# A change to a kernel

A Trainium2 kernel in raw Bass. Each change is traced through the code before it is run; then its result is given, and at the end why.

## The reference

~~~python
import numpy as np
import jax
import jax.numpy as jnp
def _softmax(x, axis=-1):
    return jax.nn.softmax(x, axis=axis)
def _gelu(x):
    return jax.nn.gelu(x, approximate=True)
def _silu(x):
    return jax.nn.silu(x)
def _sigmoid(x):
    return jax.nn.sigmoid(x)
def _layernorm(x, axis=-1, eps=1e-05):
    m = jnp.mean(x, axis=axis, keepdims=True)
    v = jnp.var(x, axis=axis, keepdims=True)
    return (x - m) / jnp.sqrt(v + eps)
def _scatter_add(tgt, idx, src, axis=0):
    return tgt.at[idx].add(src)
def _segment_sum(src, seg, n):
    return jax.ops.segment_sum(src, seg, n)
kernel_name = 'mk_adj_preln_d1_adj_r2_ef0f2d'
def setup_inputs(seed: int=0):
    np.random.seed(seed)
    _w = jnp.asarray
    def _rec_inputs():
        import jax
        import jax.numpy as jnp
        _gk = jax.random.key(seed)
        x = -0.0005207 + 1.001 * jax.random.normal(jax.random.fold_in(_gk, 1), (8192, 128), jnp.float32)
        _w = (1.0 + jnp.arange(8192, dtype=jnp.float32)) ** (-0.5)
        _w = _w / _w.mean()
        _pij = jnp.clip(0.000244141 * _w[:, None] * _w[None, :], 0.0, 1.0)
        _a = jax.random.uniform(jax.random.fold_in(_gk, 2), (8192, 8192)) < _pij
        _a = jnp.logical_or(_a, jnp.eye(8192, dtype=bool))
        _af = _a.astype(jnp.float32)
        _af = _af * jax.random.uniform(jax.random.fold_in(_gk, 3), (8192, 8192), jnp.float32, 0.05, 1)
        adj = _af
        return (x, adj)
    x, adj = _rec_inputs()
    def _L0_gnn_setup():
        import jax, jax.numpy as jnp
        import numpy as np
        ALPHA = 0.1
        N, F = (8192, 128)
        key = jax.random.key(seed)
        k1, k2, k3 = jax.random.split(key, 3)
        x = jax.random.normal(k1, (N, F), dtype=jnp.float32)
        adj = jax.random.uniform(k2, (N, N), dtype=jnp.float32)
        h = jax.random.normal(k3, (N, F), dtype=jnp.float32)
        return {'x': x, 'adj': adj, 'h': h}
    _L0_gnn_all = _L0_gnn_setup()
    _L0_gnn_in = {k: v for k, v in _L0_gnn_all.items() if k in ('h',)}
    del _L0_gnn_all
    return {'x': x, 'adj': adj, 'L0_gnn_h': _L0_gnn_in['h']}
def reference(x, adj, L0_gnn_h):
    import jax
    import jax.numpy as jnp
    def _L0_gnn_ref(x, adj, h):
        import jax, jax.numpy as jnp
        import numpy as np
        ALPHA = 0.1
        N, F = (8192, 128)
        return (1.0 - ALPHA) * (adj @ x) + ALPHA * h
    h = jnp.maximum(_layernorm(x, axis=-1), 0.0)
    x = x + _L0_gnn_ref(h, adj, L0_gnn_h)
    return x
_drawn_inputs = setup_inputs
def setup_inputs(seed=0):
    import zlib
    import numpy as np
    out = dict(_drawn_inputs(seed))
    spreads = {}
    factors = {}
    for name, (base, spread) in spreads.items():
        noise = np.random.default_rng([zlib.crc32(name.encode()), seed]).standard_normal(out[name].shape)
        drawn = base * np.exp(spread * noise) if base else spread * noise
        out[name] = jnp.asarray(drawn.astype(out[name].dtype))
    for name, factor in factors.items():
        out[name] = (out[name] * factor).astype(out[name].dtype)
    return out
~~~

## The kernel

This version passes the check below.

~~~python
from contextlib import ExitStack
import concourse.bass as bass
from concourse import mybir
F32 = mybir.dt.float32
F32R = mybir.dt.float32r
ALU = mybir.AluOpType
ACT = mybir.ActivationFunctionType
ALPHA = 0.1
EPS = 1e-05
P = 128
BM = 512
TILES_U = 4
SPLIT = (3, 2)
TILES_G = TILES_U * len(SPLIT)
SPLIT_G = sum(SPLIT)
LAST_SPLIT = 1
FIRST = 10
LAST = 15
RING = 8
EARLY = 4
SLOTS = 2
HALF = 4096.0
BELOW = 1.0 - 2.0 ** -13
def gnn_layer(nc, adj_t, x_t, h_t, out_t):
    GROUPS, F = x_t.shape[0], x_t.shape[1]
    BLOCKS, UNITS = adj_t.shape[0], adj_t.shape[1]
    KT = GROUPS * TILES_G
    BT = BM // P
    LAPS = UNITS // RING
    assert F == P and UNITS * TILES_U == KT and BLOCKS * BT == KT and UNITS % RING == 0 and UNITS % len(SPLIT) == 0
    PARTS = [SPLIT[u % len(SPLIT)] for u in range(UNITS)]
    PART0 = [sum(PARTS[:u]) for u in range(UNITS)]
    NSPLIT = PARTS[:-1] + [LAST_SPLIT]
    assert FIRST % SLOTS == 0
    def split_units(i, u):
        return i * UNITS + (u - FIRST)
    with ExitStack() as ctx:
        def sb(name, shape, dt=F32):
            return ctx.enter_context(nc.sbuf_tensor(name, shape, dt))
        def sem(name):
            return ctx.enter_context(nc.semaphore(name))
        x_sb = sb("x_sb", [P, KT, P])
        plain_h = sb("plain_h", [P, KT - sum(PARTS), F])
        h1_sb = sb("h1_sb", [P, sum(PARTS), F], F32R)
        h2_sb = sb("h2_sb", [P, sum(PARTS), F], F32R)
        e_sb = sb("e_sb", [P, sum(PARTS), F], F32R)
        adj_sb = sb("adj_sb", [P, RING, TILES_U, BM])
        early_h = sb("early_h", [P, EARLY * SPLIT_G, F])
        a1_sb = sb("a1_sb", [P, SLOTS, max(SPLIT), BM], F32R)
        a2_sb = sb("a2_sb", [P, SLOTS, max(SPLIT), BM], F32R)
        d_sb = sb("d_sb", [P, SLOTS, max(SPLIT), BM], F32R)
        base_sb = sb("base_sb", [P, BM])
        identity = sb("identity", [P, P])
        small_sb = sb("small_sb", [P, BM])
        out_sb = sb("out_sb", [P, BM])
        stats = sb("stats", [P, TILES_G, 6])
        mean2 = sb("mean2", [P, TILES_G])
        shift = sb("shift", [P, TILES_G])
        gap = sb("gap", [P, TILES_G])
        gap2 = sb("gap2", [P, TILES_G])
        spread = sb("spread", [P, TILES_G])
        within = sb("within", [P, TILES_G])
        var = sb("var", [P, TILES_G])
        std = sb("std", [P, TILES_G])
        rough = sb("rough", [P, TILES_G])
        square = sb("square", [P, TILES_G])
        error = sb("error", [P, TILES_G])
        rstd = sb("rstd", [P, TILES_G])
        large = ctx.enter_context(nc.psum_tensor("large", [P, BM], F32))
        small = ctx.enter_context(nc.psum_tensor("small", [P, BM], F32))
        rows = ctx.enter_context(nc.psum_tensor("rows", [P, 2 * TILES_G, F], F32))
        x_loaded = [sem(f"x_loaded{g}") for g in range(GROUPS)]
        end_loaded = sem("end_loaded")
        adj_loaded = [sem(f"adj_loaded{j}") for j in range(RING)]
        rows_ready = sem("rows_ready")
        cleared = sem("cleared")
        identity_ready = sem("identity_ready")
        base_loaded = sem("base_loaded")
        unit_used = sem("unit_used")
        ln_step = sem("ln_step")
        var_ready = sem("var_ready")
        std_ready = sem("std_ready")
        rstd_ready = sem("rstd_ready")
        scale_ready = sem("scale_ready")
        h_ready = sem("h_ready")
        h1_ready = sem("h1_ready")
        e_ready = sem("e_ready")
        h_split = sem("h_split")
        a1_ready = sem("a1_ready")
        a2_ready = sem("a2_ready")
        d_ready = sem("d_ready")
        a1_free = sem("a1_free")
        small_ready = sem("small_ready")
        small_copied = sem("small_copied")
        large_copied = sem("large_copied")
        base_summed = sem("base_summed")
        partly_summed = sem("partly_summed")
        out_ready = sem("out_ready")
        stored = sem("stored")
        block = ctx.enter_context(nc.Block())
        @block.sync
        def _(sp):
            def load_x(g):
                sp.dma_start(x_sb[:, g * TILES_G:(g + 1) * TILES_G, :], x_t[g]).then_inc(x_loaded[g], 16)
            def load_unit(i, u):
                sp.dma_start(adj_sb[:, u % RING, :, :], adj_t[i, u]).then_inc(adj_loaded[u % RING], 16)
            def load_base(i):
                sp.dma_start(base_sb[:, :], h_t[i]).then_inc(base_loaded, 16)
            x_ahead = {0: [1], 1: [2, 3], 2: [4], 3: [5], 4: [6], 5: [7]}
            load_x(0)
            for u in range(UNITS):
                if u >= RING:
                    sp.wait_ge(unit_used, u - RING + 1)
                load_unit(0, u)
                for g in x_ahead.get(u, []):
                    load_x(g)
            load_base(0)
            def load_block_unit(i, u):
                sp.wait_ge(unit_used, i * UNITS + (u - RING + 1))
                load_unit(i, u)
                if u == RING + 4:
                    sp.wait_ge(out_ready, i)
                    load_base(i)
            with sp.Fori(1, BLOCKS - 1) as i:
                for u in range(UNITS):
                    load_block_unit(i, u)
            for u in range(UNITS - 1):
                load_block_unit(BLOCKS - 1, u)
            sp.wait_ge(unit_used, BLOCKS * UNITS - RING)
            half = TILES_U // 2
            for at, loaded in ((0, adj_loaded[(UNITS - 1) % RING]), (half, end_loaded)):
                sp.dma_start(adj_sb[:, (UNITS - 1) % RING, at:at + half, :],
                             adj_t[BLOCKS - 1, UNITS - 1, :, at:at + half, :]).then_inc(loaded, 16)
        @block.gpsimd
        def _(pool):
            nc.gpsimd.memset(identity[:, :], 0.0).then_inc(cleared, 1)
            pool.wait_ge(cleared, 1)
            nc.gpsimd.affine_select(out=identity[:, :], in_=identity[:, :], compare_op=ALU.not_equal, fill=1.0,
                                    base=0, pattern=[[-1, P]], channel_multiplier=1).then_inc(identity_ready, 1)
            for g in range(GROUPS):
                pool.wait_ge(e_ready, g + 1)
                part = e_sb[:, g * SPLIT_G:(g + 1) * SPLIT_G, :]
                nc.gpsimd.tensor_scalar(part, part.bitcast(F32), HALF, 1.0, ALU.mult, ALU.mult).then_inc(h_split, 1)
        @block.tensor
        def _(pe):
            def turn(g):
                pe.wait_ge(x_loaded[g], 16)
                if g >= 2:
                    pe.wait_ge(h_ready, g - 1)
                for k in range(TILES_G):
                    mm = nc.tensor.transpose(rows[:, g % 2 * TILES_G + k, :], x_sb[:, g * TILES_G + k, :],
                                             identity[:, :])
                mm.then_inc(rows_ready, 1)
            def stationary(u, k):
                if k >= PARTS[u]:
                    return plain_h[:, u * TILES_U - PART0[u] + k - PARTS[u], :]
                return early_h[:, PART0[u] % (EARLY * SPLIT_G) + k, :]
            def split_products(i, u, first, last):
                s, n, count = u % SLOTS, NSPLIT[u], split_units(i, u) + 1
                if first and not isinstance(i, int):
                    pe.wait_ge(small_copied, i)
                pe.wait_ge(a1_ready, count)
                for k in range(n):
                    nc.tensor.matmul(small[:, :], h1_sb[:, PART0[u] + k, :], a1_sb[:, s, k, :],
                                     start=(first and k == 0), stop=False)
                pe.wait_ge(a2_ready, count)
                for k in range(n):
                    mm = nc.tensor.matmul(small[:, :], h2_sb[:, PART0[u] + k, :], a2_sb[:, s, k, :],
                                          start=False, stop=(last and k == n - 1))
                if last:
                    mm.then_inc(small_ready, 1)
                if first and not isinstance(i, int):
                    pe.wait_ge(large_copied, i)
                pe.wait_ge(d_ready, count)
                for k in range(n):
                    mm = nc.tensor.matmul(large[:, :], e_sb[:, PART0[u] + k, :], d_sb[:, s, k, :],
                                          start=(u == 0 and k == 0), stop=False)
                    if k == 0:
                        mm.then_inc(a1_free, 1)
                return mm
            def plain_products(i, u, k0, k1=TILES_U):
                for k in range(k0, k1):
                    mm = nc.tensor.matmul(large[:, :], stationary(u, k), adj_sb[:, u % RING, k, :],
                                          start=(u == 0 and k == 0), stop=(u == UNITS - 1 and k == TILES_U - 1))
                return mm
            def mixed_unit(i, u, first, last):
                loaded = (adj_loaded[u % RING], i * (16 * LAPS) + 16 * (u // RING + 1))
                if first or last:
                    split_products(i, u, first, last)
                    pe.wait_ge(*loaded)
                    mm = plain_products(i, u, NSPLIT[u])
                else:
                    pe.wait_ge(*loaded)
                    plain_products(i, u, NSPLIT[u])
                    mm = split_products(i, u, first, last)
                mm.then_inc(unit_used, 1)
            pe.wait_ge(identity_ready, 1)
            turn(0)
            turn(1)
            for u in range(UNITS):
                if 2 <= u + 1 < GROUPS:
                    turn(u + 1)
                if u % len(SPLIT) == 0:
                    pe.wait_ge(h_ready, u // len(SPLIT) + 1)
                if u < FIRST:
                    pe.wait_ge(adj_loaded[u % RING], 16 * (u // RING + 1))
                    plain_products(0, u, 0).then_inc(unit_used, 1)
                else:
                    if u % len(SPLIT) == 0:
                        pe.wait_ge(h_split, u // len(SPLIT) + 1)
                    mixed_unit(0, u, u == FIRST, u == UNITS - 1)
            with pe.Fori(1, BLOCKS - 1) as i:
                for u in range(UNITS):
                    mixed_unit(i, u, u == 0, u == UNITS - 1)
            pe.wait_ge(small_copied, BLOCKS - 1)
            pe.wait_ge(large_copied, BLOCKS - 1)
            for u in range(LAST):
                mixed_unit(BLOCKS - 1, u, u == 0, u == LAST - 1)
            for u in range(LAST, UNITS):
                pe.wait_ge(adj_loaded[u % RING], (BLOCKS - 1) * (16 * LAPS) + 16 * (u // RING + 1))
                if u < UNITS - 1:
                    plain_products(BLOCKS - 1, u, 0).then_inc(unit_used, 1)
            plain_products(BLOCKS - 1, UNITS - 1, 0, TILES_U // 2)
            pe.wait_ge(end_loaded, 16)
            plain_products(BLOCKS - 1, UNITS - 1, TILES_U // 2).then_inc(unit_used, 1)
        @block.scalar
        def _(act):
            def deviation(g):
                act.wait_ge(var_ready, g + 1)
                nc.scalar.activation(std[:, :], var[:, :], ACT.Sqrt).then_inc(std_ready, 1)
            def normalise(g):
                act.wait_ge(scale_ready, g + 1)
                for k in range(TILES_G):
                    j, t = k // TILES_U, k % TILES_U
                    if t < SPLIT[j]:
                        tile = early_h[:, bass.ds(g % EARLY * SPLIT_G + sum(SPLIT[:j]) + t, 1), :]
                    else:
                        at = j * TILES_U - sum(SPLIT[:j + 1]) + t
                        tile = plain_h[:, bass.ds(g * (TILES_G - SPLIT_G) + at, 1), :]
                    last = nc.scalar.activation(tile, rows[:, bass.ds(g % 2 * TILES_G + k, 1), :], ACT.Relu,
                                                scale=rstd[:, k:k + 1], bias=shift[:, k:k + 1])
                last.then_inc(h_ready, 1)
            def leading_h(g):
                act.wait_ge(h_ready, g + 1)
                nc.scalar.activation(h1_sb[:, bass.ds(g * SPLIT_G, SPLIT_G), :],
                                     early_h[:, bass.ds(g % EARLY * SPLIT_G, SPLIT_G), :], ACT.Copy,
                                     scale=BELOW / HALF).then_inc(h1_ready, 1)
            deviation(0)
            normalise(0)
            with act.Fori(1, EARLY) as g:
                deviation(g)
                leading_h(g - 1)
                normalise(g)
            with act.Fori(EARLY, GROUPS) as g:
                deviation(g)
                leading_h(g - 1)
                act.wait_ge(unit_used, (g - EARLY + 1) * len(SPLIT))
                normalise(g)
            leading_h(GROUPS - 1)
            def copy_small(i):
                act.wait_ge(small_ready, i)
                nc.scalar.activation(small_sb[:, :], small[:, :], ACT.Copy,
                                     scale=(1.0 - ALPHA) * (HALF + 1.0)).then_inc(small_copied, 1)
            def copy_large(i):
                act.wait_ge(unit_used, i * UNITS)
                nc.scalar.activation(out_sb[:, :], large[:, :], ACT.Copy,
                                     scale=1.0 - ALPHA).then_inc(large_copied, 1)
            def store(i):
                act.wait_ge(out_ready, i)
                act.dma_start(out_t[i - 1], out_sb[:, :]).then_inc(stored, 16)
            def leading_part(i, u):
                s, n = u % SLOTS, NSPLIT[u]
                act.wait_ge(adj_loaded[u % RING], i * (16 * LAPS) + 16 * (u // RING + 1))
                act.wait_ge(a1_free, split_units(i, u) + 1)
                nc.scalar.activation(a1_sb[:, s, 0:n, :], adj_sb[:, u % RING, 0:n, :],
                                     ACT.Copy, scale=BELOW).then_inc(a1_ready, 1)
            def rest(i, u):
                if u == 0:
                    copy_small(i)
                if u == 1:
                    copy_large(i)
                if u == 8:
                    store(i)
                if u == UNITS - 1:
                    act.wait_ge(stored, i * 16)
            for u in range(FIRST, UNITS):
                leading_part(0, u)
            with act.Fori(1, BLOCKS - 1) as i:
                for u in range(UNITS):
                    leading_part(i, u)
                    rest(i, u)
            for u in range(UNITS):
                if u < LAST:
                    leading_part(BLOCKS - 1, u)
                rest(BLOCKS - 1, u)
            copy_small(BLOCKS)
            store(BLOCKS)
            act.wait_ge(stored, 16 * BLOCKS)
        @block.vector
        def _(dve):
            dve.sem_inc(a1_free, SLOTS)
            def normalisation(g):
                STEPS = 6
                dve.wait_ge(rows_ready, g + 1)
                for k in range(TILES_G):
                    last = nc.vector.bn_stats(stats[:, k, :], rows[:, bass.ds(g % 2 * TILES_G + k, 1), :])
                last.then_inc(ln_step, 1)
                dve.wait_ge(ln_step, g * STEPS + 1)
                nc.vector.tensor_tensor(gap[:, :], stats[:, :, 1], stats[:, :, 4], ALU.subtract)
                nc.vector.tensor_tensor(spread[:, :], stats[:, :, 2], stats[:, :, 5], ALU.add)
                nc.vector.tensor_tensor(mean2[:, :], stats[:, :, 1], stats[:, :, 4],
                                        ALU.add).then_inc(ln_step, 1)
                dve.wait_ge(ln_step, g * STEPS + 2)
                nc.vector.tensor_scalar(within[:, :], spread[:, :], 1.0 / F, EPS, ALU.mult, ALU.add)
                nc.vector.scalar_tensor_tensor(gap2[:, :], gap[:, :], 0.25, gap[:, :],
                                               ALU.mult, ALU.mult).then_inc(ln_step, 1)
                dve.wait_ge(ln_step, g * STEPS + 3)
                nc.vector.tensor_tensor(var[:, :], within[:, :], gap2[:, :], ALU.add).then_inc(var_ready, 1)
                dve.wait_ge(std_ready, g + 1)
                nc.vector.reciprocal(rough[:, :], std[:, :]).then_inc(ln_step, 1)
                dve.wait_ge(ln_step, g * STEPS + 4)
                nc.vector.tensor_tensor(square[:, :], rough[:, :], rough[:, :], ALU.mult).then_inc(ln_step, 1)
                dve.wait_ge(ln_step, g * STEPS + 5)
                nc.vector.scalar_tensor_tensor(error[:, :], square[:, :], -0.5, var[:, :],
                                               ALU.mult, ALU.mult).then_inc(ln_step, 1)
                dve.wait_ge(ln_step, g * STEPS + 6)
                if not isinstance(g, int):
                    dve.wait_ge(h_ready, g)
                nc.vector.scalar_tensor_tensor(rstd[:, :], error[:, :], 1.5, rough[:, :],
                                               ALU.add, ALU.mult).then_inc(rstd_ready, 1)
                dve.wait_ge(rstd_ready, g + 1)
                nc.vector.scalar_tensor_tensor(shift[:, :], mean2[:, :], -0.5, rstd[:, :],
                                               ALU.mult, ALU.mult).then_inc(scale_ready, 1)
            def trailing_h(g):
                dve.wait_ge(h1_ready, g + 1)
                part = bass.ds(g * SPLIT_G, SPLIT_G)
                h1 = h1_sb[:, part, :].bitcast(F32)
                h = early_h[:, bass.ds(g % EARLY * SPLIT_G, SPLIT_G), :]
                nc.vector.scalar_tensor_tensor(h2_sb[:, part, :], h1, -HALF, h, ALU.mult, ALU.add)
                nc.vector.scalar_tensor_tensor(e_sb[:, part, :], h1, -(HALF + 1.0), h,
                                               ALU.mult, ALU.add).then_inc(e_ready, 1)
            normalisation(0)
            with dve.Fori(1, GROUPS) as g:
                normalisation(g)
                trailing_h(g - 1)
            trailing_h(GROUPS - 1)
            def base(i):
                dve.wait_ge(base_loaded, i * 16 + 16)
                nc.vector.scalar_tensor_tensor(base_sb[:, :], base_sb[:, :], ALPHA, x_sb[:, bass.ds(i * BT, BT), :],
                                               ALU.mult, ALU.add).then_inc(base_summed, 1)
            def finish(i, at_end=False):
                dve.wait_ge(base_summed, i)
                dve.wait_ge(small_copied, i)
                nc.vector.tensor_tensor(base_sb[:, :], base_sb[:, :], small_sb[:, :],
                                        ALU.add).then_inc(partly_summed, 1)
                dve.wait_ge(partly_summed, i)
                if at_end:
                    dve.wait_ge(unit_used, BLOCKS * UNITS)
                    nc.vector.scalar_tensor_tensor(out_sb[:, :], large[:, :], 1.0 - ALPHA, base_sb[:, :],
                                                   ALU.mult, ALU.add).then_inc(out_ready, 1)
                    return
                dve.wait_ge(large_copied, i)
                nc.vector.tensor_tensor(out_sb[:, :], out_sb[:, :], base_sb[:, :],
                                        ALU.add).then_inc(out_ready, 1)
            def trailing_parts(i, u):
                s, n, count = u % SLOTS, NSPLIT[u], split_units(i, u) + 1
                a = adj_sb[:, u % RING, 0:n, :]
                a1 = a1_sb[:, s, 0:n, :].bitcast(F32)
                dve.wait_ge(a1_ready, count)
                if not (isinstance(i, int) and i == 0 and u < FIRST + SLOTS):
                    dve.wait_ge(unit_used, i * UNITS + (u - SLOTS + 1))
                nc.vector.tensor_tensor(a2_sb[:, s, 0:n, :], a, a1, ALU.subtract).then_inc(a2_ready, 1)
                nc.vector.scalar_tensor_tensor(d_sb[:, s, 0:n, :], a1, 1.0 + 1.0 / HALF, a,
                                               ALU.mult, ALU.subtract).then_inc(d_ready, 1)
            for u in range(FIRST, UNITS):
                trailing_parts(0, u)
            base(0)
            with dve.Fori(1, BLOCKS - 1) as i:
                for u in range(UNITS):
                    trailing_parts(i, u)
                    if u == 2:
                        finish(i)
                    if u == 12:
                        base(i)
            for u in range(LAST):
                trailing_parts(BLOCKS - 1, u)
                if u == 2:
                    finish(BLOCKS - 1)
                if u == 12:
                    base(BLOCKS - 1)
            finish(BLOCKS, at_end=True)
def kernel(x, adj, L0_gnn_h):
    import numpy as np
    import concourse.bacc as bacc
    from concourse.bass_utils import run_bass_kernel_spmd
    x, adj, h = (np.asarray(a) for a in (x, adj, L0_gnn_h))
    N, F = x.shape
    blocks, units = N // BM, N // (P * TILES_U)
    def transposed(a, rows):
        return np.ascontiguousarray(a.reshape(-1, rows, F).transpose(0, 2, 1))
    arrays = {
        "adj_t": np.ascontiguousarray(adj.reshape(blocks, BM, units, TILES_U, P).transpose(0, 2, 4, 3, 1)),
        "x_t": transposed(x, TILES_G * P),
        "h_t": transposed(h, BM),
    }
    nc = bacc.Bacc("TRN2", target_bir_lowering=False, num_devices=1,
                   dynamic_dma_scratch_size=1024)
    args = [nc.dram_tensor(name, a.shape, F32, kind="ExternalInput").ap() for name, a in arrays.items()]
    out = nc.dram_tensor("out_t", (blocks, F, BM), F32, kind="ExternalOutput").ap()
    gnn_layer(nc, *args, out)
    r = run_bass_kernel_spmd(nc, [arrays], core_ids=[0])
    return np.ascontiguousarray(r.results[0]["out_t"].transpose(0, 2, 1).reshape(N, F))
~~~

## The check

Each version is built for the chip and then run in the instruction-level simulator with its race detector on. The run must end, and the outputs must be finite and agree with the reference within bounds. A version can fail by a data race, a semaphore race, a deadlock, NaN or inf, wrong values, a read of memory that it has not written, or a refusal by the build. The simulator fills memory that was never written with NaN and refuses most reads of bytes that still belong to an earlier tile.

## Change 1, to the kernel above

~~~diff
--- before.py
+++ after.py
@@ -13,8 +13,8 @@
 SPLIT = (3, 2)
 TILES_G = TILES_U * len(SPLIT)
 SPLIT_G = sum(SPLIT)
-LAST_SPLIT = 1
-FIRST = 10
+FEWER = {14:2}
+FIRST = 12
 LAST = 15
 RING = 8
 EARLY = 4
@@ -30,7 +30,7 @@
     assert F == P and UNITS * TILES_U == KT and BLOCKS * BT == KT and UNITS % RING == 0 and UNITS % len(SPLIT) == 0
     PARTS = [SPLIT[u % len(SPLIT)] for u in range(UNITS)]
     PART0 = [sum(PARTS[:u]) for u in range(UNITS)]
-    NSPLIT = PARTS[:-1] + [LAST_SPLIT]
+    NSPLIT = [FEWER.get(u, n) for u, n in enumerate(PARTS)]
     assert FIRST % SLOTS == 0
     def split_units(i, u):
         return i * UNITS + (u - FIRST)
@@ -69,6 +69,7 @@
         large = ctx.enter_context(nc.psum_tensor("large", [P, BM], F32))
         small = ctx.enter_context(nc.psum_tensor("small", [P, BM], F32))
         rows = ctx.enter_context(nc.psum_tensor("rows", [P, 2 * TILES_G, F], F32))
+        begin_loaded = sem("begin_loaded")
         x_loaded = [sem(f"x_loaded{g}") for g in range(GROUPS)]
         end_loaded = sem("end_loaded")
         adj_loaded = [sem(f"adj_loaded{j}") for j in range(RING)]
@@ -107,7 +108,9 @@
             def load_base(i):
                 sp.dma_start(base_sb[:, :], h_t[i]).then_inc(base_loaded, 16)
             x_ahead = {0: [1], 1: [2, 3], 2: [4], 3: [5], 4: [6], 5: [7]}
-            load_x(0)
+            half = TILES_G // 2
+            sp.dma_start(x_sb[:, 0:half, :], x_t[0, :, 0:half * P]).then_inc(begin_loaded, 16)
+            sp.dma_start(x_sb[:, half:TILES_G, :], x_t[0, :, half * P:TILES_G * P]).then_inc(x_loaded[0], 16)
             for u in range(UNITS):
                 if u >= RING:
                     sp.wait_ge(unit_used, u - RING + 1)
@@ -144,13 +147,14 @@
         @block.tensor
         def _(pe):
             def turn(g):
-                pe.wait_ge(x_loaded[g], 16)
+                pe.wait_ge(begin_loaded if g == 0 else x_loaded[g], 16)
                 if g >= 2:
-                    pe.wait_ge(h_ready, g - 1)
+                    pe.wait_ge(h_ready, (g - 1) * TILES_G)
                 for k in range(TILES_G):
-                    mm = nc.tensor.transpose(rows[:, g % 2 * TILES_G + k, :], x_sb[:, g * TILES_G + k, :],
-                                             identity[:, :])
-                mm.then_inc(rows_ready, 1)
+                    if g == 0 and k == TILES_G // 2:
+                        pe.wait_ge(x_loaded[0], 16)
+                    nc.tensor.transpose(rows[:, g % 2 * TILES_G + k, :], x_sb[:, g * TILES_G + k, :],
+                                        identity[:, :]).then_inc(rows_ready, 1)
             def stationary(u, k):
                 if k >= PARTS[u]:
                     return plain_h[:, u * TILES_U - PART0[u] + k - PARTS[u], :]
@@ -200,11 +204,12 @@
             for u in range(UNITS):
                 if 2 <= u + 1 < GROUPS:
                     turn(u + 1)
-                if u % len(SPLIT) == 0:
-                    pe.wait_ge(h_ready, u // len(SPLIT) + 1)
                 if u < FIRST:
                     pe.wait_ge(adj_loaded[u % RING], 16 * (u // RING + 1))
-                    plain_products(0, u, 0).then_inc(unit_used, 1)
+                    for k in range(TILES_U):
+                        pe.wait_ge(h_ready, u * TILES_U + k + 1)
+                        mm = plain_products(0, u, k, k + 1)
+                    mm.then_inc(unit_used, 1)
                 else:
                     if u % len(SPLIT) == 0:
                         pe.wait_ge(h_split, u // len(SPLIT) + 1)
@@ -237,11 +242,10 @@
                     else:
                         at = j * TILES_U - sum(SPLIT[:j + 1]) + t
                         tile = plain_h[:, bass.ds(g * (TILES_G - SPLIT_G) + at, 1), :]
-                    last = nc.scalar.activation(tile, rows[:, bass.ds(g % 2 * TILES_G + k, 1), :], ACT.Relu,
-                                                scale=rstd[:, k:k + 1], bias=shift[:, k:k + 1])
-                last.then_inc(h_ready, 1)
+                    nc.scalar.activation(tile, rows[:, bass.ds(g % 2 * TILES_G + k, 1), :], ACT.Relu,
+                                         scale=rstd[:, k:k + 1], bias=shift[:, k:k + 1]).then_inc(h_ready, 1)
             def leading_h(g):
-                act.wait_ge(h_ready, g + 1)
+                act.wait_ge(h_ready, g * TILES_G + TILES_G)
                 nc.scalar.activation(h1_sb[:, bass.ds(g * SPLIT_G, SPLIT_G), :],
                                      early_h[:, bass.ds(g % EARLY * SPLIT_G, SPLIT_G), :], ACT.Copy,
                                      scale=BELOW / HALF).then_inc(h1_ready, 1)
@@ -301,8 +305,8 @@
             dve.sem_inc(a1_free, SLOTS)
             def normalisation(g):
                 STEPS = 6
-                dve.wait_ge(rows_ready, g + 1)
                 for k in range(TILES_G):
+                    dve.wait_ge(rows_ready, g * TILES_G + (k + 1))
                     last = nc.vector.bn_stats(stats[:, k, :], rows[:, bass.ds(g % 2 * TILES_G + k, 1), :])
                 last.then_inc(ln_step, 1)
                 dve.wait_ge(ln_step, g * STEPS + 1)
@@ -325,7 +329,7 @@
                                                ALU.mult, ALU.mult).then_inc(ln_step, 1)
                 dve.wait_ge(ln_step, g * STEPS + 6)
                 if not isinstance(g, int):
-                    dve.wait_ge(h_ready, g)
+                    dve.wait_ge(h_ready, g * TILES_G)
                 nc.vector.scalar_tensor_tensor(rstd[:, :], error[:, :], 1.5, rough[:, :],
                                                ALU.add, ALU.mult).then_inc(rstd_ready, 1)
                 dve.wait_ge(rstd_ready, g + 1)
~~~

### Trace

1. The diff, hunk by hunk.
- Constants: `FEWER = {14:2}` replaces `LAST_SPLIT`; `FIRST` goes from 10 to 12. Touches `split_units`, `early_h` reads, `a1_*` counts.
- `NSPLIT` comes from `FEWER`: unit 14 splits 2 tiles, unit 15 splits 2.
- New semaphore `begin_loaded`.
- `load_x(0)` becomes two DMAs into `x_sb[:, 0:4]` and `x_sb[:, 4:8]`.
- `turn`: new load waits, a rescaled `h_ready` wait, `rows_ready` incremented per transpose into PSUM `rows`.
- Block 0 on TensorE: the group wait on `h_ready` goes, per-tile waits come for `u < FIRST`.
- `normalise` increments `h_ready` per tile; `leading_h` rescaled.
- `normalisation`: `rows_ready` waited per tile; the `h_ready` wait rescaled.

2. Sizes. GROUPS = 8, BLOCKS = 16, UNITS = 16, TILES_G = 8, SPLIT_G = 5. PARTS = 3,2,3,2,…; PART0[u] = 0,3,5,8,…, so PART0[14] = 35 and PART0[15] = 38. `rows` is [128, 16, 128] fp32, 512 bytes per tile and 8 KiB per partition. The Trainium skill, page "PSUM — Partial Sum Buffer", gives 2 KiB per bank. With `large` and `small` one bank each before it, `rows` tiles 0-3, 4-7, 8-11 and 12-15 each fill one bank; under any other alignment neighbouring tiles still share banks.

3. The split load. `x_t[0, :, 0:512]` goes to `x_sb[:, 0:4, :]`, 512 elements per partition on each side, each half on its own semaphore with 16. `turn(0)` waits on `begin_loaded` for k = 0..3 and on `x_loaded[0]` before k = 4. `base(0)` reads `x_sb[:, 0:4]` on VectorE, which has earlier waited on `rows_ready`, raised after `begin_loaded`. The name `half` is reassigned to 2 before the final loop, and nothing between uses it. Closed by `pe.wait_ge(x_loaded[0], 16)`.

4. Does the per-tile `rows_ready` let VectorE read a bank that TensorE is still writing? Before the change `dve.wait_ge(rows_ready, g + 1)` was met only by the last of 8 transposes. Now, for g = 0:
- k = 0: TensorE writes `rows[:, 0, :]` and raises `rows_ready` to 1.
- VectorE passes `dve.wait_ge(rows_ready, g * TILES_G + (k + 1))` at value 1 and runs `bn_stats` on `rows[:, 0, :]`.
- TensorE goes on to `rows[:, 1, :]`, `rows[:, 2, :]`, `rows[:, 3, :]`, bytes 512-2047 of the same bank, on all 128 partitions. No wait stands before these; the only wait inside the loop is on the DMA at k = 4.
So the read of tile 0 and the writes of tiles 1-3 are on one bank and the same quadrants, on two engines, with no semaphore between them in either direction. The bytes read are themselves complete, since the increment rides on the transpose.

5. Is disjointness of columns enough? The same PSUM page states that a TensorE write and a VectorE read on one bank and quadrant collide even at different columns, that the error is raised, and that guards go by bank and quadrant, not by address. The overlap repeats: tile 4 against 5-7 in g = 0, tile 8 against 9-11 in g = 1, and for g = 7 the wait at 57 releases the read of tile 8 while tiles 9-11 are unwritten or in flight. For g = 0 VectorE has nothing else to do and sits at this wait, so the overlap is also likely in time. This is a PSUM bank conflict in the first instructions of the kernel.

6. Rescaled `h_ready`. `normalise(g)` takes it from 8g to 8g + 8. `turn(g)` waits (g − 1)·8: g = 2 gives 8, the end of `normalise(0)`, the last reader of tiles 0-7; g = 7 gives 48, the end of `normalise(5)`, which used tiles 8-15. The `bn_stats` reads of that half precede `scale_ready`. `leading_h(g)` waits 8g + 8, and VectorE waits 8g before overwriting `rstd` and `shift`. All match the old meaning. One engine increments each of `h_ready` and `rows_ready` in order, so each value has one source.

7. Per-tile waits in block 0. Unit u, tile k is tile number 4u + k overall; `normalise(g)` writes tile 8g + k' with j = k' // 4, so the count 4u + k + 1 names exactly that tile: u = 0, k = 0 waits 1; u = 5, k = 3 waits 24; u = 11, k = 3 waits 48. These matmuls read SBUF and write `large`, a bank apart from `rows`. `start` holds only at u = 0, k = 0. For u ≥ 12 the removed `h_ready` wait is covered by `h_split` ≥ u // 2 + 1, which follows `e_ready`, `h1_ready` and `leading_h`'s wait on all 8 tiles.

8. `early_h` with FIRST = 12. It holds 4 groups. Unit 10 reads slots 25 % 20 = 5.., group 5; unit 11 reads 28 % 20 = 8, 9. `normalise(g)` for g ≥ 4 waits `unit_used` ≥ (g − 3)·2, so group 4 overwrites group 0 after units 0 and 1. After block 0 it holds groups 4-7. In every block unit 14 runs `plain_products(i, 14, 2)`: k = 2 < PARTS = 3 reads slot 35 % 20 + 2 = 17, group 7, never overwritten; k = 3 reads `plain_h`. Unit 15 splits both parts and takes k = 2, 3 from `plain_h`; in the last block it reads slots 18, 19, also group 7. The values are the right ones.

9. Split counts. `split_units(0, 12)` = 0, so counts are 1..4 in block 0 and 16 − 12 + 1 = 5 at i = 1, u = 0: continuous. `a1_free` starts at 2 and gains one per split unit; 12 % 2 = 0 keeps slots aligned. `trailing_parts` skips the `unit_used` wait for u = 12, 13, the first use of each slot; u = 14 waits 13, the end of unit 12. `small` starts at u = 12; `large` was started at u = 0.

10. Deadlock. `turn(u + 1)` before unit u needs `h_ready` ≥ 8u, that is `normalise(u − 1)`; for u = 6 that is `normalise(5)`, needing `unit_used` ≥ 4, met after unit 3. For u = 5, `normalise(4)` needs 2. `normalise(7)` needs 8, and units 0-7 need only groups 0-3. Unit 12 needs `h_split` ≥ 7: `leading_h(6)` comes before that wait on ScalarE, and `trailing_h(6)` follows `normalisation(7)`, which needs `h_ready` ≥ 56 from `normalise(6)`. No cycle forms.

11. Weighing. Loads, counts, indices and values hold. One fault remains: `bn_stats` on a tile of `rows` is unordered with transposes into the next tiles of the same bank. The missing order exists on every schedule and is met in `turn(0)`. The doubt is whether the detector tracks by bank or by byte; the Trainium skill does not say. The forecast is a data race in the form of a PSUM bank conflict.

Verdict before the run: it fails with a data race (chance of passing: 17 in 100).

### Result

The version failed with a data race.

~~~text
PsumBankConflict: PSUM bank conflict (core 0): DVE READ(rows) and the earlier PE WRITE(rows) both use PSUM bank 2, partitions 0-31, and nothing orders them: the earlier instruction is PE instruction #4 and engine DVE is only synchronized with PE instructions through #1.
Prior Instruction I-292 :  PE Matmult out=[dt.float32@rows_set+384:[[2048, 128], [1, 128]]] in=[dt.float32@identity_set:[[128, 128], [1, 128]], dt.float32@x_sb_set+384:[[8192, 128], [1, 128]]] start_tensor_calc=True stop_tensor_calc=True is_transpose=True tile_size=(128, 128) tile_position=(0, 0)  update:S[rows_ready]++1
Current Instruction I-1527 : DVE BNStats wait:S[rows_ready]>=1 out=[dt.float32@stats_set:[[48, 128], [1, 6]]] in=[dt.float32@rows_set:[[2048, 128], [1, 128]]] 
~~~

## Trying a fix

Steps 4 and 5 found it: PE instruction #4 (I-292, offset 384) is the transpose into tile 3; I-1527 is `bn_stats` on tile 0, released at `rows_ready` 1. The repair must wait per bank of BT = 4 tiles, keeping the early start on the first half.

~~~diff
--- before.py
+++ after.py
@@ -307,5 +307,6 @@
                 STEPS = 6
                 for k in range(TILES_G):
-                    dve.wait_ge(rows_ready, g * TILES_G + (k + 1))
+                    if k % BT == 0:
+                        dve.wait_ge(rows_ready, g * TILES_G + (k + BT))
                     last = nc.vector.bn_stats(stats[:, k, :], rows[:, bass.ds(g % 2 * TILES_G + k, 1), :])
                 last.then_inc(ln_step, 1)
~~~

VectorE now waits for 8g + 4 before tiles 0-3 of a group and 8g + 8 before tiles 4-7. With `rows` starting at bank 2, each set of four fills one bank, so the four transposes there are complete before any read. The eight increments per group still match the last wait, and `turn(0)` raises 4 without needing VectorE, so no new deadlock appears. A hidden fault in the per-tile `h_ready` waits or in FIRST = 12 remains the main risk. Chance of passing: 90 in 100.

The patched version passed the check.

The run confirms that one wait per bank orders every `bn_stats` read behind the four transposes into its bank; the patched version was not run on a chip. The patch cures the fault. It gives up only the overlap of reads and transposes inside one bank and keeps the start after the first half. The hunks for `FIRST`, `FEWER` and `h_ready` passed together with it; none was tested alone.

## Why change 1 failed

The rule comes from the Trainium skill, page "PSUM — Partial Sum Buffer": two engines on one bank and quadrant collide even at disjoint columns, so guards go by bank and quadrant, of which going by bank is the simple form. The original kernel was protected by one increment after all 8 transposes.

By that page, a chip raises `PSUM_COLLISION` (status 1004) and the reader mostly gets wrong data when the accesses overlap in time; not run on a chip.

The trace in hindsight. Steps 4 and 5 decided it, and they hold. Step 2 assumed that `large` and `small` take one bank each ahead of `rows`; "PSUM bank 2" agrees with that. The doubt of step 11 is settled: the detector does not go by bytes alone, as the two accesses share no byte and it names a bank and partitions 0-31. The patched version keeps the lines cleared in steps 3 and 6-10.

To carry over. When a semaphore on a PSUM tensor is refined from one increment per group to one per tile, work out how many tiles share a 2 KiB bank and check that every access by another engine to that bank and quadrant is ordered, before or after, against each TensorE write there.
